# A change to a kernel

A Trainium2 kernel in raw Bass. Each change is traced through the code before it is run; then its result is given, and at the end why.

## The inputs

The reference program's inputs, by name, type and shape:

~~~text
x: float32 [1024, 512]
src: int32 [17408]
dst: int32 [17408]
L0_gnn_W: float32 [512, 512]
L0_gnn_b: float32 [512]
L0_gnn_diffusion_weights: float32 [4]
L0_ffn_Wg: float32 [512, 64]
L0_ffn_bg: float32 [64]
L0_ffn_W1: float32 [64, 512, 256]
L0_ffn_b1: float32 [64, 256]
L0_ffn_W2: float32 [64, 256, 512]
L0_ffn_b2: float32 [64, 512]
L0_ffn_gamma: float32 [512]
L0_ffn_beta: float32 [512]
L1_gnn_W1: float32 [512, 1024]
L1_gnn_att_src1: float32 [8, 128]
L1_gnn_att_dst1: float32 [8, 128]
L1_gnn_b1: float32 [1024]
L1_gnn_W2: float32 [1024, 512]
L1_gnn_att_src2: float32 [8, 64]
L1_gnn_att_dst2: float32 [8, 64]
L1_gnn_b2: float32 [512]
L1_ffn_Wr: float32 [512, 8]
L1_ffn_br: float32 [8]
L1_ffn_W1: float32 [8, 512, 256]
L1_ffn_b1: float32 [8, 256]
L1_ffn_W2: float32 [8, 256, 512]
L1_ffn_b2: float32 [8, 512]
~~~

## The kernel

This version passes the check below. Parts that the changes do not touch are left out, as marked.

~~~python
from contextlib import ExitStack
import concourse.bass as bass
from concourse import mybir
ALU = mybir.AluOpType
ACT = mybir.ActivationFunctionType
F32 = mybir.dt.float32
F32R = mybir.dt.float32r
BF16 = mybir.dt.bfloat16
F16 = mybir.dt.float16
I32 = mybir.dt.int32
U32 = mybir.dt.uint32
X = mybir.AxisListType.X
RMAX = bass.bass_isa.ReduceOp.max
P = 128
KIB = 1024
NEG = -1.0e30
LN_EPS = 1e-5
NEG_SLOPE = 0.2
def build(nc, ins, out):
    x_d, src_d, dst_d = ins["x"], ins["src"], ins["dst"]
    N, D = x_d.shape
    E = src_d.shape[0]
    NT = N // P
    KD = D // P
    STEPS = ins["L0_gnn_diffusion_weights"].shape[0] - 1
# ... lines 26 to 33 left out
    EC = 4
    EP = EC * P
    EQ = E // EP
    assert E % EP == 0 and EQ <= P and N == 8 * P
    ctx = ExitStack()
    with ctx:
        used = []
        def sem(name):
            used.append(nc.alloc_semaphore(name))
            return used[-1]
# ... lines 44 to 49 left out
        def place(name, shape, dt, at):
            return nc.alloc_sbuf_tensor_at(name, shape, dt, offset=BASE + at)
# ... lines 52 to 54 left out
        PS = ctx.enter_context(nc.psum_tensor("PS", [P, 8, 512], F32))
        x = place("x_res", [P, NT, D], F32, 0)
        xln = place("xln", [P, NT, D], F32, 16 * KIB)
        xT = place("xT", [P, KD, N], F32, 32 * KIB)
        CT = place("CT", [P, NT, N], F32, 48 * KIB)
        mask = place("mask", [P, NT, N], BF16, 80 * KIB)
        iota = place("iota", [P, N], F16, 96 * KIB)
        ident = place("ident", [P, P], F32, 98 * KIB)
        onesb = place("onesb", [P, P], BF16, 98 * KIB + 512)
        before = place("before", [P, P], BF16, 98 * KIB + 768)
        zerob = place("zerob", [P, 512], BF16, 99 * KIB)
        iotaf = place("iotaf", [P, NX0], F32, 100 * KIB)
        ones1 = place("ones1", [1, P], F32, 100 * KIB + 256)
        st = place("st", [P, NT, 6], F32, 101 * KIB)
        mv = place("mv", [P, NT, 2], F32, 101 * KIB + 256)
        ve = place("ve", [P, NT], F32, 101 * KIB + 320)
        sq = place("sq", [P, NT], F32, 101 * KIB + 352)
        rs = place("rs", [P, NT], F32, 101 * KIB + 384)
        tq = place("tq", [P, NT], F32, 101 * KIB + 416)
        rowsum = place("rowsum", [P, NT], F32, 101 * KIB + 448)
        rinv = place("rinv", [P, NT], F32, 101 * KIB + 480)
        wdiff = place("wdiff", [P, STEPS + 1], F32, 101 * KIB + 512)
        nmt = place("nmt", [P, NT], F32, 101 * KIB + 544)
        xs_dram = [nc.dram_tensor(f"xs{n}_scratch", (N * k + P, D), F32, kind="Internal").ap() for n, k in ((0, TOPK), (1, 1))]
        ys_dram = [nc.dram_tensor(f"ys{n}_scratch", (N * k + P, D), F32, kind="Internal").ap() for n, k in ((0, TOPK), (1, 1))]
        NB0 = NX0 + (N * TOPK) // (P + 1)
        NB1 = NX1 + (N - NX1) // P
        q_dram = [nc.dram_tensor(f"q{n}_scratch", (HEADS, N), F32, kind="Internal").ap() for n in (1, 2)]
        a_dram = [nc.dram_tensor(f"a{n}_scratch", (2 * HEADS, N), F32, kind="Internal").ap() for n in (1, 2)]
        def bcast(v, n):
            return v.rearrange("(o n) -> o n", o=1).to_broadcast([P, n])
# ... lines 86 to 91 left out
        def layernorm(name, src, xln, xT, loaded=None):
            s_stat, s_sqrt, s_tiles = sem(name + "_stat"), sem(name + "_sqrt"), sem(name + "_tiles")
            s_turned, s_moved = sem(name + "_turned"), sem(name + "_moved")
            s_chain = sem(name + "_chain")
            with nc.Block() as block:
                @block.vector
                def _(dve):
                    n = [0]
                    def link(ins):
                        n[0] += 1
                        ins.then_inc(s_chain, 1)
                        dve.wait_ge(s_chain, n[0])
                    if loaded is not None:
                        dve.wait_ge(loaded, 16)
                    for t in range(NT):
                        last = dve.bn_stats(st[:, t, :], src[:, t, :])
                    link(last)
                    for t in range(NT):
                        last = dve.bn_aggr(mv[:, t, :], st[:, t, :])
                    link(last)
                    dve.tensor_scalar(ve[:], mv[:, :, 1], LN_EPS, None, ALU.add).then_inc(s_stat, 1)
                    dve.wait_ge(s_sqrt, 1)
                    link(dve.reciprocal(tq[:], sq[:]))
                    link(dve.tensor_tensor(tq[:], tq[:], ve[:], ALU.mult))
                    link(dve.tensor_tensor(tq[:], tq[:], sq[:], ALU.add))
                    link(dve.tensor_scalar(tq[:], tq[:], 0.5, None, ALU.mult))
                    link(dve.reciprocal(rs[:], tq[:]))
                    for t in range(NT):
                        dve.tensor_scalar(xln[:, t, :], src[:, t, :], mv[:, t, 0:1], rs[:, t:t + 1],
                                          ALU.subtract, ALU.mult).then_inc(s_tiles, 1)
                @block.scalar
                def _(act):
                    act.wait_ge(s_stat, 1)
                    act.activation(sq[:], ve[:], ACT.Sqrt).then_inc(s_sqrt, 1)
                    for t in range(NT):
                        act.wait_ge(s_turned, t + 1)
                        act.copy(xT[:, :, t * P:(t + 1) * P],
                                 PS[:, t % 2, :].rearrange("p (k n) -> p k n", k=KD)).then_inc(s_moved, 1)
                @block.tensor
                def _(pe):
                    for t in range(NT):
# ... lines 133 to 135 left out
                        for k in range(KD):
                            last = pe.transpose(PS[:, t % 2, k * P:(k + 1) * P], xln[:, t, k * P:(k + 1) * P],
                                                ident[:])
                        last.then_inc(s_turned, 1)
# ... lines 140 to 144 left out
        tilf = place("tilf", [EQ, EP], F32, 122 * KIB)
        C = place("C", [P, NT, N], F32, 112 * KIB)
        adj = place("adj", [P, NT, N], F32R, 144 * KIB)
        oh_src = place("oh_src", [P, 2, EC, N], BF16, 176 * KIB)
# ... lines 149 to 155 stand in the diff
        qcol = place("qcol", [EQ, 2], F32, 206 * KIB + 160)
        act8 = place("act8", [EQ, 2, NT], F32, 206 * KIB + 192)
# ... lines 158 to 170 stand in the diff
                sp.dma_start(dstq[:], dst_d.rearrange("(q e) -> q e", e=EP)).then_inc(s_in_e, 16)
# ... lines 172 to 178 stand in the diff
                n = [0]
                def link(ins):
                    n[0] += 1
                    ins.then_inc(s_chp, 1)
                    pool.wait_ge(s_chp, n[0])
                pool.iota(iota[:], [[1, N]], 0, 0, allow_small_or_imprecise_dtypes=True)
                pool.iota(qcol[:, 0:1], [[0, 1]], 1, 1, allow_small_or_imprecise_dtypes=True)
                pool.iota(qcol[:, 1:2], [[0, 1]], EQ, -1, allow_small_or_imprecise_dtypes=True)
                pool.iota(iotaf[:], [[1, NX0]], 0, 0, allow_small_or_imprecise_dtypes=True)
# ... lines 188 to 193 stand in the diff
                pool.affine_select(ident[:], ident[:], [[1, P]], ALU.not_equal, 1.0, base=0,
                                   channel_multiplier=-1).then_inc(s_const, 1)
                pool.wait_ge(s_reach, 1)
# ... lines 197 to 204 stand in the diff
            def _(dve):
                n = [0]
                def link(ins):
                    n[0] += 1
                    ins.then_inc(s_chain, 1)
                    dve.wait_ge(s_chain, n[0])
# ... lines 211 to 219 left out
                link(dve.tensor_scalar(act8[:, 1, :], iotaf[0:EQ, 0:NT], tmm[:, 1:2], None, ALU.is_le))
                link(dve.tensor_tensor(act8[:, 0, :], act8[:, 0, :], act8[:, 1, :], ALU.mult))
                dve.tensor_scalar(reach[:, 0:NT], act8[:, 0, :], qcol[:, 0:1], None, ALU.mult)
                dve.tensor_scalar(reach[:, NT:2 * NT], act8[:, 0, :], qcol[:, 1:2], None,
# ... lines 224 to 229 stand in the diff
                link(dve.tensor_scalar(LO, LO, float(EQ - 1), None, ALU.min))
                link(dve.tensor_scalar(HI, LO, 1.0, None, ALU.add))
                link(dve.tensor_tensor(HI, HI, reachm[0:1, 0:NT], ALU.max))
                link(dve.tensor_tensor(CNT, HI, LO, ALU.subtract))
                link(dve.tensor_tensor_scan(END, CNT, CNT, 0.0, ALU.add, ALU.bypass))
                link(dve.tensor_tensor(BEG, END, CNT, ALU.subtract))
                link(dve.tensor_tensor(DEL, LO, BEG, ALU.subtract))
# ... lines 237 to 243 stand in the diff
                    shift = dve.value_load(rowi[0:1, 2, t:t + 1], min_val=-NT * EQ, max_val=EQ)
                    with dve.Fori(first, last) as u:
                        q = within(dve.snap(u + shift), 0, EQ - 1)
                        slot = within(dve.snap(u % 2), 0, 1)
                        dve.wait_ge(s_free, u + 1)
                        for c in range(EC):
                            dve.tensor_scalar(oh_src[:, bass.ds(slot, 1), c, :], iota[:],
                                              eT[:, 0, c, bass.ds(q, 1)], None, ALU.is_equal)
                            ins_ = dve.tensor_scalar(oh_dst[:, bass.ds(slot, 1), c, :],
# ... lines 253 to 287 stand in the diff
                pe.wait_ge(s_eflt, 1)
                for a, e in enumerate((srcf, dstf)):
                    for c in range(EC):
                        last = pe.transpose(PS[:, 0, (EC * a + c) * EQ:(EC * a + c + 1) * EQ],
                                            e[:, c * P:(c + 1) * P], ident[0:EQ, 0:EQ])
                last.then_inc(s_eturn, 1)
# ... lines 294 to 304 stand in the diff
                        slot = within(pe.snap(u % 2), 0, 1)
                        pe.wait_ge(s_hot, u + 1)
                        for c in range(EC):
                            for h in range(2):
                                mm = pe.matmul(PS[:, 2 * (t % 2) + h, :], oh_dst[:, bass.ds(slot, 1), c, :],
                                               oh_src[:, bass.ds(slot, 1), c, h * 512:(h + 1) * 512],
                                               start=False, stop=False)
                        mm.then_inc(s_free, 1)
# ... lines 313 to 328 stand in the diff
        least1 = place("least1", [P, 2, N], F32, 192 * KIB)
        cur = place("cur", [P, 2, D], F32, 202 * KIB)
        phase()
        s_sum, s_cur, s_hi, s_lo, s_acc = (sem("gnn_" + k) for k in ("sum", "cur", "hi", "lo", "acc"))
        s_chain = sem("gnn_chain")
        s_one, s_ln, s_none, s_log = (sem("gnn_" + k) for k in ("one", "ln", "none", "log"))
# ... lines 335 to 341 stand in the diff
                    pool.tensor_scalar(least1[:, s % 2, :], CT[:, s, :], 1.0, None, ALU.max).then_inc(s_one, 1)
                    pool.tensor_scalar(CT[:, s, :], CT[:, s, :], 0.0, NEG, ALU.is_equal, ALU.mult
# ... lines 344 to 387 stand in the diff
                def link(ins):
                    n_link[0] += 1
                    ins.then_inc(s_chain, 1)
                    dve.wait_ge(s_chain, n_link[0])
                def logs(s):
                    dve.wait_ge(s_ln, s + 1)
# ... lines 394 to 421 stand in the diff
        def routing(name, X0, K, logits_w, bias_d, b2_d, flat, NB, xs, xln, xT, sb, prefetch):
            s_w, s_log, s_logm, s_exp, s_pick = (sem(f"{name}_{k}") for k in ("w", "logits", "moved", "exp", "pick"))
            s_rank, s_pos, s_jt, s_sc, s_behind = (sem(f"{name}_{k}") for k in ("rank", "pos", "jtab", "scattered", "behind"))
            s_chain, s_lead, s_gate = sem(name + "_chain"), sem(name + "_lead"), sem(name + "_gate")
            s_sw = sem(name + "_sw")
            s_tw, s_twm, s_ready = sem(name + "_tw"), sem(name + "_twm"), sem(name + "_ready")
# ... lines 428 to 432 left out
            jtab, c0, c1, own, owni, start, starti = (
                sb[k] for k in ("jtab", "c0", "c1", "own", "owni", "start", "starti"))
# ... lines 435 to 437 left out
            with nc.Block() as block:
                @block.sync
                def _(sp):
                    sp.dma_start(wg[:], logits_w.rearrange("(k p) n -> p k n", p=P)).then_inc(s_w, 16)
                    sp.dma_start(bg[:], bcast(bias_d, X0)).then_inc(s_w, 16)
                    sp.dma_start(b2s[:], b2_d).then_inc(s_w, 16)
                    prefetch(sp)
                    sp.dma_start(xs[N * K:N * K + P, :], xln[:, 0, :]).then_inc(s_behind, 16)
                    sp.wait_ge(s_behind, 16)
                @block.gpsimd
                def _(pool):
                    pool.iota(jtab[:], [[1, NO], [0, X0]], 0, 0, allow_small_or_imprecise_dtypes=True).then_inc(s_jt, 1)
                    pool.wait_ge(s_pos, 1)
                    for t in range(NT):
                        for k in range(K):
                            pool.indirect_dma_start(xs, bass.IndirectOffsetOnAxis(posi[:, t, k:k + 1], 0),
                                                    xln[:, t, :], None).then_inc(s_sc, 16)
                    pool.wait_ge(s_sc, 16 * NT * K)
                @block.tensor
                def _(pe):
                    pe.wait_ge(s_w, 48)
                    for t in range(NT):
                        if t >= 2:
                            pe.wait_ge(s_logm, t - 1)
                        for k in range(KD):
                            mm = pe.matmul(PS[:, t % 2, 0:X0], xT[:, k, t * P:(t + 1) * P], wg[:, k, :],
                                           start=(k == 0), stop=(k == KD - 1))
# ... lines 465 to 474 left out
                    for t in range(NT):
                        mm = pe.transpose(PS[0:X0, 6 + t // 4, (t % 4) * P:(t % 4 + 1) * P], sw[:, t, :], ident[:])
                    mm.then_inc(s_tw, 1)
                @block.scalar
                def _(act):
# ... lines 480 to 482 left out
                    for t in range(NT if K > 1 else 0):
                        act.wait_ge(s_ready, t + 1)
                        act.activation(lg[:, t, :], lg[:, t, :], ACT.Exp, bias=nm[:, t:t + 1],
                                       accum_out=sm[:, t:t + 1]).then_inc(s_exp, 1)
                    act.wait_ge(s_tw, 1)
                    act.copy(swT[:], PS[0:X0, 6:8, :].rearrange("p a n -> p (a n)")).then_inc(s_twm, 1)
                @block.vector
                def _(dve):
                    n = [0]
                    def link(ins):
                        n[0] += 1
                        ins.then_inc(s_chain, 1)
                        dve.wait_ge(s_chain, n[0])
                    dve.wait_ge(s_w, 48)
                    for t in range(NT):
# ... lines 498 to 504 left out
                        dve.tensor_scalar(nm[:, t:t + 1], nm[:, t:t + 1], -1.0, None, ALU.mult).then_inc(s_ready, 1)
# ... lines 506 to 518 left out
                    last = dve.tensor_tensor(M[:].rearrange("p t k e -> p (t k) e"),
# ... lines 520 to 555 left out
                    if K > 1:
                        for t in range(NT):
                            last = dve.tensor_scalar(top[:, t, :], top[:, t, :], rm[:, t:t + 1], None, ALU.mult)
                        link(last)
                        for t in range(NT):
                            last = dve.tensor_scalar(sw[:, t, :], M[:, t, 0, :], top[:, t, 0:1], None, ALU.mult)
                        link(last)
                        for t in range(NT):
                            last = dve.scalar_tensor_tensor(sw[:, t, :], M[:, t, 1, :], top[:, t, 1:2], sw[:, t, :],
                                                            ALU.mult, ALU.add)
                        last.then_inc(s_sw, 1)
# ... lines 567 to 571 left out
                    rows = cnt if flat else more
# ... lines 573 to 666 left out
        def attention_vectors(pool):
            s_wc, s_att, s_prod = [sem("v_w0"), sem("v_w1")], sem("v_att"), sem("v_prod")
# ... lines 669 to 676 left out
            for i, (W_d, src, dst, v, k, c) in enumerate(parts):
# ... lines 678 to 687 left out
                for a in range(2):
                    pool.tensor_tensor(prod[:], wc[:, i % 2, :], attc[:, a, :], ALU.mult).then_inc(s_prod, 1)
# ... lines 690 to 704 left out
        def experts(tag, blocks, table, W1_d, W2_d, b1_d, xs, ys, rows, loop, s_w, fetched, owner=None,
# ... lines 706 to 708 left out
            s_clear = sem(tag + "_clear")
# ... lines 710 to 728 left out
            with nc.Block() as block:
# ... lines 730 to 787 left out
                def _(act):
# ... lines 789 to 791 left out
                    def body(e, g, j, last):
# ... lines 793 to 795 left out
                        for c in range(HC):
                            a = act.activation(hT[:, j % 2, c, :], PS[:, 2 + j % 2, c * P:(c + 1) * P], ACT.Relu,
                                               bias=b1T[:, c, col])
# ... lines 799 to 821 left out
                def _(dve):
                    def turned(e, j):
# ... lines 824 to 827 left out
                    def moved(e, g, j):
# ... lines 829 to 856 left out
        s_t, s_tm, s_h, s_hm, s_y, s_ym = (sem("x1_" + k) for k in ("t", "tm", "h", "hm", "y", "ym"))
        with nc.Block() as block:
# ... lines 859 to 901 left out
            def _(act):
                def body(j):
                    e = act.value_load(owni[0:1, bass.ds(j, 1)], min_val=0, max_val=NX0 - 1)
                    act.wait_ge(s_h, j + 1)
                    for c in range(HC):
                        a = act.activation(hT[:, 0, c, :], PS[:, 2, c * P:(c + 1) * P], ACT.Relu,
                                           bias=b1T[:, c, bass.ds(e, 1)])
# ... lines 909 to 924 left out
        s_yb, s_gb = [sem(f"c0_yb{j}") for j in range(4)], sem("c0_gb")
        s_bias, s_sum, s_stat, s_sqrt, s_chain = (sem("c0_" + k) for k in ("bias", "sum", "stat", "sqrt", "chain"))
        s_scale, s_norm, s_beta, s_scaled = (sem("c0_" + k) for k in ("scale", "norm", "beta", "scaled"))
        with nc.Block() as block:
            @block.sync
            def _(sp):
                sp.dma_start(gamma[:], bcast(ins["L0_ffn_gamma"], D)).then_inc(s_gb, 16)
                sp.dma_start(beta[:], bcast(ins["L0_ffn_beta"], D)).then_inc(s_gb, 16)
            @block.gpsimd
            def _(pool):
                for t in range(NT):
                    if t >= 4:
                        pool.wait_ge(s_sum, t - 3)
# ... lines 938 to 944 left out
            def _(pe):
                for t in range(NT):
                    if t >= 4:
                        pe.wait_ge(s_sum, t - 3)
# ... lines 949 to 951 left out
            def _(act):
                act.wait_ge(s_stat, 1)
                act.activation(sq[:], ve[:], ACT.Sqrt).then_inc(s_sqrt, 1)
                act.wait_ge(s_scale, 1)
                for t in range(NT):
                    act.activation(o0[:, t, :], o0[:, t, :], ACT.Identity, bias=shift[:, t:t + 1],
                                   scale=rs[:, t:t + 1]).then_inc(s_norm, 1)
            @block.vector
            def _(dve):
                n = [0]
                def link(ins):
                    n[0] += 1
                    ins.then_inc(s_chain, 1)
                    dve.wait_ge(s_chain, n[0])
                top = r0["top"]
                for t in range(NT):
# ... lines 968 to 972 left out
                    dve.scalar_tensor_tensor(o0[:, t, :], yb[:, t % 4, 1, :], top[:, t, 1:2], o0[:, t, :],
                                             ALU.mult, ALU.add).then_inc(s_sum, 1)
                    dve.wait_ge(s_sum, t + 1)
                    link(dve.bn_stats(st[:, t, :], o0[:, t, :]))
                    last = dve.bn_aggr(mv[:, t, :], st[:, t, :])
                link(last)
                dve.tensor_scalar(ve[:], mv[:, :, 1], LN_EPS, None, ALU.add).then_inc(s_stat, 1)
                dve.wait_ge(s_sqrt, 1)
# ... lines 981 to 985 left out
                dve.scalar_tensor_tensor(shift[:], mv[:, :, 0], -1.0, rs[:], ALU.mult, ALU.mult).then_inc(s_scale, 1)
                dve.wait_ge(s_gb, 32)
                dve.wait_ge(s_beta, NT)
                for t in range(NT + 1):
                    if t < NT:
                        dve.wait_ge(s_norm, t + 1)
                        dve.tensor_tensor(o0[:, t, :], o0[:, t, :], gamma[:], ALU.mult).then_inc(s_scaled, 1)
                    if t:
                        dve.wait_ge(s_scaled, t)
                        last = dve.tensor_tensor(x[:, t - 1, :], x[:, t - 1, :], o0[:, t - 1, :], ALU.add)
# ... lines 996 to 1009 left out
        masked = place("masked", [P, N], F32, 106 * KIB)
# ... lines 1011 to 1017 left out
        def attend(tag, KI, CH, xT, W, W_d, v, h, bias_d, adr, qdr, final):
            F = HEADS * CH
            FH = F // 2
            PER = min(512 // (CH + 1), 4)
            NBK = -(-NT // PER)
            SLOPE = 1 / NEG_SLOPE
            PAIRS = HEADS * NT
            RELU, ASB = wide(4), wide(6)
# ... lines 1026 to 1030 left out
            if final:
                bias = place(tag + "_bias", [P, F], F32, 16 * KIB)
# ... lines 1033 to 1035 left out
            s_in, s_w = [sem(f"{tag}_rows{j}") for j in range(2)], [sem(f"{tag}_w{j}") for j in range(2)]
            s_a, s_am, s_row, s_b, s_bm, s_h, s_hm, s_ones, s_as, s_max, s_q, s_qc, s_qrow = (
                sem(f"{tag}_{k}") for k in ("a", "am", "row", "b", "bm", "h", "hm", "ones", "as", "max", "q", "qc",
                                            "qrow"))
            s_bias, s_relu, s_sum, s_all, s_exp, s_O, s_ev, s_tr, s_xm, s_chain = (
                sem(f"{tag}_{k}") for k in ("bias", "relu", "sum", "scores", "exp", "O", "ev", "tr", "xm", "chain"))
            s_oT, s_z, s_ze, s_ln = (sem(f"{tag}_{k}") for k in ("oT", "z", "ze", "ln"))
            with nc.Block() as block:
                @block.sync
                def _(sp):
# ... lines 1046 to 1054 left out
                    for hd in range(HEADS):
                        if hd >= 2:
                            sp.wait_ge(s_exp, NT * (hd - 1))
                        sp.dma_start(adb[:, hd % 2, :], bcast(adr[HEADS + hd], N)).then_inc(s_in[hd % 2], 16)
# ... lines 1059 to 1062 left out
                        sp.dma_start(qb[:, hd % 2, :], bcast(qdr[hd], N)).then_inc(s_in[hd % 2], 16)
                        if final and hd == 4:
                            sp.wait_ge(s_hm, 2 * NT)
                            sp.dma_start(bias[:], bcast(bias_d, F)).then_inc(s_bias, 16)
# ... lines 1067 to 1069 left out
                def _(pool):
                    pool.memset(h[:, :, :, CH:CH + 1], 1.0).then_inc(s_ones, 1)
                    for k in range(PAIRS):
# ... lines 1073 to 1076 left out
                        pool.tensor_tensor(am[:, k % RING, :], CT[:, s, :], qb[:, hd % 2, :], ALU.add
                                           ).then_inc(s_sum, 1)
                @block.scalar
                def _(act):
                    def relu(k):
# ... lines 1082 to 1085 left out
                        act.activation(RELU, adb[:, hd % 2, :], ACT.Relu, bias=ab[:, s, hd:hd + 1]
                                       ).then_inc(s_relu, 1)
                    def exp(k):
# ... lines 1089 to 1091 left out
                        act.activation(PT[:, k % PR, :], am[:, k % RING, :], ACT.Exp, bias=as02[:, s, hd:hd + 1],
                                       scale=1 - NEG_SLOPE).then_inc(s_exp, 1)
                    def moved(hd):
                        act.wait_ge(s_O, NT * hd + NT)
                        wait(act, s_tr, hd)
                        act.copy(oT[:], PS[0:CH + 1, 0:2, :].rearrange("p a n -> p (a n)")).then_inc(s_oT, 1)
                    def out(hd, half):
                        act.wait_ge(s_tr, 2 * hd + half + 1)
                        act.activation(x2T[:, hd, half * 512:(half + 1) * 512], PS[:, 3, :], ACT.Relu,
                                       bias=b1T2[:, hd:hd + 1]).then_inc(s_xm, 1)
                    def h_moved(half, t, bank):
                        act.wait_ge(s_h, half * NT + t + 1)
                        act.copy(h[:, t, half * HEADS // 2:(half + 1) * HEADS // 2, 0:CH],
                                 PS[:, bank, 0:FH].rearrange("p (h c) -> p h c", c=CH)).then_inc(s_hm, 1)
                    act.wait_ge(s_a, 1)
                    act.copy(aTs[:], PS[0:2 * HEADS, 4:6, :].rearrange("p a n -> p (a n)")).then_inc(s_am, 1)
# ... lines 1108 to 1113 left out
                    for k in range(PAIRS):
# ... lines 1115 to 1120 left out
                        if final and s == 1 and hd:
                            moved(hd - 1)
# ... lines 1123 to 1130 left out
                    else:
                        moved(HEADS - 1)
                        for t in range(NT):
                            act.wait_ge(s_z, t + 1)
                            act.activation(zt[:, t % 2, :], zo[:, t, :], ACT.Exp, bias=nmt[:, t:t + 1],
                                           accum_out=sq[:, t:t + 1]).then_inc(s_ze, 1)
                            act.wait_ge(s_ze, t + 1)
                        act.activation(ve[:], sq[:], ACT.Ln).then_inc(s_ln, 1)
                @block.vector
                def _(dve):
                    def link(ins, n, s=s_chain):
                        ins.then_inc(s, 1)
                        dve.wait_ge(s, n)
                    def maxed(hd, t):
                        if t == 0:
# ... lines 1146 to 1152 stand in the diff
                        a_dst = ab[:, :, HEADS + hd:HEADS + hd + 1].rearrange("p t o -> p (t o)")
                        link(dve.tensor_tensor(zx[:], mrow[:, hd % 2, :], a_dst, ALU.add), 3 * hd + 1, s_qc)
                        link(dve.scalar_tensor_tensor(zx[:], zx[:], SLOPE, zx[:], ALU.mult, ALU.max), 3 * hd + 2, s_qc)
                        link(dve.tensor_tensor(zx[:], a_dst, zx[:], ALU.subtract), 3 * hd + 3, s_qc)
                        wait(dve, s_qrow, 16 * (hd - 1))
                        dve.tensor_scalar(q4[:, hd % 2, :], zx[:], 1 / (SLOPE - 1), None, ALU.mult).then_inc(s_q, 1)
                    def counted(k):
                        dve.wait_ge(s_sum, k + 1)
                        dve.wait_ge(s_relu, k + 1)
                        dve.tensor_tensor(am[:, k % RING, :], RELU, am[:, k % RING, :], ALU.add).then_inc(s_all, 1)
                    def normed(hd):
# ... lines 1164 to 1171 left out
                        link(dve.reciprocal(rd[:, 0:NBK * PER], dn[:, 0:NBK * PER]), 2 * hd + 2)
                        scale = rd[:, 0:NBK * PER].rearrange("p (b t) -> p b t", t=PER).unsqueeze(3).to_broadcast(
# ... lines 1174 to 1179 left out
                        dve.tensor_tensor(dst.rearrange("p (b t) c -> p b t c", t=PER), O[:, :, :, 0:CH], scale,
                                          ALU.mult).then_inc(s_ev, 1)
# ... lines 1182 to 1184 left out
                    dve.tensor_scalar(as02[:], ab[:, :, 0:HEADS], NEG_SLOPE, None, ALU.mult).then_inc(s_bm, 1)
# ... lines 1186 to 1201 left out
                    if final:
# ... lines 1203 to 1205 left out
                        for t in range(NT):
                            n += 2
                            link(dve.tensor_tensor(zo[:, t, :], zo[:, t, :], bias[:], ALU.add), n - 1)
                            link(dve.tensor_reduce(dn[:, 0:1], zo[:, t, :], X, ALU.max), n)
                            dve.tensor_scalar(nmt[:, t:t + 1], dn[:, 0:1], -1.0, None, ALU.mult).then_inc(s_z, 1)
                            dve.wait_ge(s_z, t + 1)
                        dve.wait_ge(s_ln, 1)
                        link(dve.tensor_tensor(ve[:], ve[:], nmt[:], ALU.subtract), n + 1)
                        for t in range(NT):
                            last = dve.scalar_tensor_tensor(x[:, t, :], zo[:, t, :], ve[:, t:t + 1], x[:, t, :],
                                                            ALU.subtract, ALU.add)
                        link(last, n + 2)
                @block.tensor
                def _(pe):
                    for half in range(2):
                        for k in range(KI):
                            mm = pe.matmul(PS[0:2 * HEADS, 4 + half, :], v[:, k, :], xT[:, k, half * 512:(half + 1) * 512],
# ... lines 1223 to 1225 left out
                    for t in range(NT):
                        mm = pe.transpose(PS[:, 3, t * 2 * HEADS:(t + 1) * 2 * HEADS], aTs[:, t * P:(t + 1) * P],
                                          ident[0:2 * HEADS, 0:2 * HEADS])
# ... lines 1229 to 1261 left out
                    def rows(hd, moved):
                        pe.wait_ge(s_oT, hd + 1)
                        wait(pe, s_ev, hd)
                        wait(pe, s_hm, NT + moved)
# ... lines 1266 to 1269 left out
                    def turned(hd, half, moved):
                        pe.wait_ge(s_ev, hd + 1)
                        wait(pe, s_xm, 2 * hd + half)
                        pe.wait_ge(s_hm, NT + moved)
# ... lines 1274 to 1338 left out
        s_zb, s_bias, s_sum, s_add, s_out = [sem(f"f_zb{t}") for t in range(NT)], sem("f_bias"), sem("f_sum"), sem("f_add"), sem("f_out")
        with nc.Block() as block:
# ... lines 1341 to 1357 left out
            def _(dve):
                for t in range(NT):
                    dve.wait_ge(s_zb[t], 16)
                    dve.wait_ge(s_bias, t + 1)
                    dve.tensor_tensor(zb[:, t, :], zb[:, t, :], PS[:, t, :], ALU.add).then_inc(s_sum, 1)
                    dve.wait_ge(s_sum, t + 1)
                    dve.scalar_tensor_tensor(x[:, t, :], zb[:, t, :], r1["gate"][:, t:t + 1], x[:, t, :],
                                             ALU.mult, ALU.add).then_inc(s_add, 1)
# ... lines 1366 to 1383 left out
~~~

## The check

Each version is built for the chip and then run in the instruction-level simulator with its race detector on. The run must end, and the outputs must be finite and agree with the reference within bounds. A version can fail by a data race, a semaphore race, a deadlock, NaN or inf, wrong values, a read of memory that it has not written, or a refusal by the build. The simulator fills memory that was never written with NaN and refuses most reads of bytes that still belong to an earlier tile.

## Change 1, to the kernel above

~~~diff
--- before.py
+++ after.py
@@ -149,7 +149,9 @@
         oh_dst = place("oh_dst", [P, 2, EC, P], BF16, 202 * KIB)
         eT = place("eT", [P, 2, EC, EQ], F32, 204 * KIB)
         W0 = place("W0", [P, KD, D], F32, 192 * KIB)
-        b0 = place("b0", [P, D], F32, 200 * KIB)
+        b0 = place("b0", [1, D], F32, 200 * KIB)
+        nmr = place("nmr", [P, NT], F32, 206 * KIB + 640)
+        far = place("far", [P, 1], F32, 206 * KIB + 672)
         reach = place("reach", [EQ, 2 * NT], F32, 206 * KIB)
         reachm = place("reachm", [EQ, 2 * NT], F32, 206 * KIB + 64)
         tmm = place("tmm", [EQ, 2], F32, 206 * KIB + 128)
@@ -158,13 +160,21 @@
         rows = place("rows", [1, 6, NT], F32, 206 * KIB + 256)
         rowi = place("rowi", [1, 3, NT], I32, 206 * KIB + 512)
         both = place("both", [P, 2, N], F32, 176 * KIB)
+        sgn = place("sgn", [P, NT, N], BF16, 160 * KIB)
+        hi_x = place("hi_x", [P, NT, D], F32R, 16 * KIB)
+        lo_x = place("lo_x", [P, KD, N], F32R, 32 * KIB)
+        def by_tile(a, t):
+            return a[:, :, t * P:(t + 1) * P]
         s_in_x, s_in_e, s_in_w = lasting("in_x"), lasting("in_edges"), lasting("in_w")
         phase()
         s_const, s_eflt, s_eturn, s_eT = sem("const"), sem("edges_float"), sem("edges_turned"), sem("eT_ready")
         s_reach, s_reachm, s_range = sem("reach"), sem("reach_max"), sem("range_ready")
         s_free, s_hot, s_tile, s_C = sem("onehot_free"), sem("onehot_ready"), sem("C_summed"), sem("C_moved")
-        s_ctt, s_ctm, s_both, s_adj = sem("CT_turned"), sem("CT_moved"), sem("both_ready"), sem("adj_moved")
+        s_ctt, s_both, s_adj = sem("CT_turned"), sem("both_ready"), sem("adj_moved")
         s_chain, s_chp = sem("prep_chain"), sem("prep_chain_pool")
+        s_stat, s_sqrt, s_rs, s_norm = (sem("ln0_" + k) for k in ("stat", "sqrt", "rs", "norm"))
+        s_xt, s_xtm, s_h0, s_hi0, s_lo0 = (sem("h0_" + k) for k in ("turned", "moved", "sum", "hi", "lo"))
+        s_mask, s_sgn = sem("mask_ready"), sem("signs_ready")
         with nc.Block() as block:
             @block.sync
             def _(sp):
@@ -172,7 +182,7 @@
                 sp.dma_start(srcq[:], src_d.rearrange("(q e) -> q e", e=EP)).then_inc(s_in_e, 16)
                 sp.dma_start(x[:], x_d.rearrange("(t p) d -> p t d", p=P)).then_inc(s_in_x, 16)
                 sp.dma_start(W0[:], ins["L0_gnn_W"].rearrange("(k p) n -> p k n", p=P)).then_inc(s_in_w, 16)
-                sp.dma_start(b0[:], bcast(ins["L0_gnn_b"], D)).then_inc(s_in_w, 16)
+                sp.dma_start(b0[:], ins["L0_gnn_b"].rearrange("(o n) -> o n", o=1)).then_inc(s_in_w, 16)
                 sp.dma_start(wdiff[:], bcast(ins["L0_gnn_diffusion_weights"], STEPS + 1)).then_inc(s_in_w, 16)
             @block.gpsimd
             def _(pool):
@@ -188,6 +198,7 @@
                 pool.memset(onesb[:], 1.0)
                 pool.memset(ones1[:], 1.0)
                 pool.memset(zerob[:], 0.0)
+                pool.memset(far[:], -NEG)
                 pool.memset(ident[:], 0.0)
                 link(pool.memset(before[:], 1.0))
                 pool.affine_select(before[:], before[:], [[1, P]], ALU.is_gt, 0.0, base=0, channel_multiplier=-1)
@@ -197,8 +208,7 @@
                 pool.partition_all_reduce(reachm[:], reach[:], EQ, RMAX).then_inc(s_reachm, 1)
                 for t in range(NT):
                     own = slice(t * P, (t + 1) * P)
-                    pool.wait_ge(s_C, t + 1)
-                    link(pool.tensor_scalar(mask[:, t, :], C[:, t, :], 0.0, NEG, ALU.is_equal, ALU.mult))
+                    pool.wait_ge(s_mask, t + 1)
                     link(pool.affine_select(mask[:, t, own], mask[:, t, own], [[1, P]], ALU.not_equal, 0.0, base=0,
                                             channel_multiplier=-1))
             @block.vector
@@ -224,6 +234,10 @@
                                   ALU.mult).then_inc(s_reach, 1)
                 dve.wait_ge(s_eturn, 1)
                 dve.tensor_copy(eT[:].rearrange("p a c q -> p (a c q)"), PS[:, 0, 0:2 * EC * EQ]).then_inc(s_eT, 1)
+                dve.wait_ge(s_in_x, 16)
+                for t in range(NT):
+                    last = dve.bn_stats(st[:, t, :], x[:, t, :])
+                link(last)
                 dve.wait_ge(s_reachm, 1)
                 LO, HI, CNT, END, BEG, DEL = (rows[:, k, :] for k in range(6))
                 link(dve.tensor_scalar(LO, reachm[0:1, NT:2 * NT], -1.0, float(EQ), ALU.mult, ALU.add))
@@ -237,7 +251,24 @@
                 dve.tensor_copy(rowi[:, 0, :], BEG)
                 dve.tensor_copy(rowi[:, 1, :], END)
                 dve.tensor_copy(rowi[:, 2, :], DEL).then_inc(s_range, 1)
+                for t in range(NT):
+                    last = dve.bn_aggr(mv[:, t, :], st[:, t, :])
+                link(last)
+                dve.tensor_scalar(ve[:], mv[:, :, 1], LN_EPS, None, ALU.add).then_inc(s_stat, 1)
                 dve.wait_ge(s_range, 1)
+                def scales():
+                    dve.wait_ge(s_sqrt, 1)
+                    link(dve.reciprocal(tq[:], sq[:]))
+                    link(dve.tensor_tensor(tq[:], tq[:], ve[:], ALU.mult))
+                    link(dve.tensor_tensor(tq[:], tq[:], sq[:], ALU.add))
+                    link(dve.tensor_scalar(tq[:], tq[:], 0.5, None, ALU.mult))
+                    link(dve.reciprocal(rs[:], tq[:]))
+                    dve.scalar_tensor_tensor(nmr[:], mv[:, :, 0], -1.0, rs[:], ALU.mult, ALU.mult).then_inc(s_rs, 1)
+                def remainder(t):
+                    dve.wait_ge(s_hi0, t + 1)
+                    dve.tensor_tensor(by_tile(lo_x, t), PS[:, 5, :].rearrange("p (k n) -> p k n", k=KD),
+                                      hi_x[:, t, :].bitcast(F32).rearrange("p (k n) -> p k n", k=KD), ALU.subtract
+                                      ).then_inc(s_lo0, 1)
                 for t in range(NT):
                     first = dve.value_load(rowi[0:1, 0, t:t + 1], min_val=0, max_val=NT * EQ)
                     last = dve.value_load(rowi[0:1, 1, t:t + 1], min_val=1, max_val=NT * EQ)
@@ -253,35 +284,58 @@
                                                      iota[:, t * P:(t + 1) * P],
                                                      eT[:, 1, c, bass.ds(q, 1)], None, ALU.is_equal)
                         ins_.then_inc(s_hot, 1)
+                    if t == 0:
+                        scales()
+                    else:
+                        remainder(t - 1)
+                remainder(NT - 1)
+                dve.wait_ge(s_sgn, NT)
                 for i in range(NT):
                     own = slice(i * P, (i + 1) * P)
-                    dve.wait_ge(s_ctt, i + 1)
                     if i >= 2:
                         dve.wait_ge(s_adj, i - 1)
-                    if i == 0:
-                        dve.wait_ge(s_C, NT)
-                    link(dve.tensor_tensor(both[:, i % 2, :], C[:, i, :],
-                                           PS[:, 4 + 2 * (i % 2):6 + 2 * (i % 2), :].rearrange("p a n -> p (a n)"),
-                                           ALU.add))
-                    link(dve.tensor_scalar(both[:, i % 2, :], both[:, i % 2, :], 1.0, None, ALU.min, ALU.add,
-                                           accum_out=rowsum[:, i:i + 1]))
+                    link(dve.scalar_tensor_tensor(both[:, i % 2, :], C[:, i, :], 1.0, sgn[:, i, :], ALU.min, ALU.max))
                     dve.tensor_tensor(both[:, i % 2, own], both[:, i % 2, own], ident[:],
                                       ALU.add).then_inc(s_both, 1)
-                    dve.wait_ge(s_ctm, i + 1)
                     dve.tensor_tensor(CT[:, i, own], CT[:, i, own], ident[:], ALU.add)
-                link(dve.tensor_scalar(rowsum[:], rowsum[:], 1.0, 1.0, ALU.add, ALU.max))
+                dve.wait_ge(s_adj, NT)
+                link(dve.tensor_scalar(rowsum[:], rowsum[:], 1.0, None, ALU.max))
                 link(dve.reciprocal(rinv[:], rowsum[:]))
             @block.scalar
             def _(act):
+                def turned_x(t):
+                    act.wait_ge(s_xt, t + 1)
+                    act.copy(by_tile(xT, t), PS[:, 4, :].rearrange("p (k n) -> p k n", k=KD)).then_inc(s_xtm, 1)
+                def turned_C(t):
+                    act.wait_ge(s_ctt, t + 1)
+                    PC = PS[:, 6:8, :].rearrange("p a (i n) -> p (a i) n", n=P)
+                    act.copy(by_tile(CT, t), PC)
+                    act.activation(by_tile(sgn, t), PC, ACT.Sign).then_inc(s_sgn, 1)
+                act.wait_ge(s_stat, 1)
+                act.activation(sq[:], ve[:], ACT.Sqrt).then_inc(s_sqrt, 1)
+                act.wait_ge(s_rs, 1)
+                for t in range(NT):
+                    act.activation(xln[:, t, :], x[:, t, :], ACT.Identity, bias=nmr[:, t:t + 1],
+                                   scale=rs[:, t:t + 1]).then_inc(s_norm, 1)
                 for t in range(NT):
                     act.wait_ge(s_tile, t + 1)
                     act.copy(C[:, t, :], PS[:, 2 * (t % 2):2 * (t % 2) + 2, :].rearrange("p a n -> p (a n)")
                              ).then_inc(s_C, 1)
+                    act.activation(mask[:, t, :], PS[:, 2 * (t % 2):2 * (t % 2) + 2, :].rearrange("p a n -> p (a n)"),
+                                   ACT.Relu, bias=far[:], scale=NEG).then_inc(s_mask, 1)
+                    if t == 0:
+                        turned_x(0)
+                    else:
+                        turned_C(t - 1)
+                    if t + 1 < NT:
+                        turned_x(t + 1)
+                    act.wait_ge(s_h0, t + 1)
+                    act.copy(hi_x[:, t, :], PS[:, 5, :]).then_inc(s_hi0, 1)
+                turned_C(NT - 1)
                 for i in range(NT):
                     act.wait_ge(s_both, i + 1)
-                    act.copy(CT[:, i, :], PS[:, 4 + 2 * (i % 2):6 + 2 * (i % 2), :].rearrange("p a n -> p (a n)")
-                             ).then_inc(s_ctm, 1)
-                    act.copy(adj[:, i, :], both[:, i % 2, :]).then_inc(s_adj, 1)
+                    act.activation(adj[:, i, :], both[:, i % 2, :], ACT.Copy, accum_out=rowsum[:, i:i + 1]
+                                   ).then_inc(s_adj, 1)
             @block.tensor
             def _(pe):
                 pe.wait_ge(s_const, 1)
@@ -294,11 +348,36 @@
                 pe.wait_ge(s_eT, 1)
                 pe.wait_ge(s_range, 1)
                 pe.sem_inc(s_free, 2)
+                def turn_x(t):
+                    pe.wait_ge(s_norm, t + 1)
+                    if t:
+                        pe.wait_ge(s_xtm, t)
+                    for k in range(KD):
+                        mm = pe.transpose(PS[:, 4, k * P:(k + 1) * P], xln[:, t, k * P:(k + 1) * P], ident[:])
+                    mm.then_inc(s_xt, 1)
+                def turn_C(t):
+                    pe.wait_ge(s_C, t + 1)
+                    if t:
+                        pe.wait_ge(s_sgn, t)
+                    for i in range(NT):
+                        mm = pe.transpose(PS[:, 6 + i // 4, (i % 4) * P:(i % 4 + 1) * P], C[:, t, i * P:(i + 1) * P],
+                                          ident[:])
+                    mm.then_inc(s_ctt, 1)
+                def first_h(t):
+                    pe.wait_ge(s_xtm, t + 1)
+                    if t:
+                        pe.wait_ge(s_hi0, t)
+                        pe.wait_ge(s_lo0, t)
+                    else:
+                        pe.wait_ge(s_in_w, 48)
+                    for k in range(KD):
+                        pe.matmul(PS[:, 5, :], xT[:, k, t * P:(t + 1) * P], W0[:, k, :], start=(k == 0), stop=False)
+                    pe.matmul(PS[:, 5, :], ones1[:], b0[:], start=False, stop=True).then_inc(s_h0, 1)
                 for t in range(NT):
                     first = pe.value_load(rowi[0:1, 0, t:t + 1], min_val=0, max_val=NT * EQ)
                     last = pe.value_load(rowi[0:1, 1, t:t + 1], min_val=1, max_val=NT * EQ)
                     if t >= 2:
-                        pe.wait_ge(s_C, t - 1)
+                        pe.wait_ge(s_mask, t - 1)
                     for h in range(2):
                         pe.matmul(PS[:, 2 * (t % 2) + h, :], onesb[:], zerob[:], start=True, stop=False)
                     with pe.Fori(first, last) as u:
@@ -313,16 +392,15 @@
                     for h in range(2):
                         mm = pe.matmul(PS[:, 2 * (t % 2) + h, :], onesb[:], zerob[:], start=False, stop=True)
                     mm.then_inc(s_tile, 1)
-                pe.wait_ge(s_C, NT)
-                for i in range(NT):
-                    if i >= 2:
-                        pe.wait_ge(s_ctm, i - 1)
-                    for j in range(NT):
-                        mm = pe.transpose(PS[:, 4 + 2 * (i % 2) + j // 4, (j % 4) * P:(j % 4 + 1) * P],
-                                          C[:, j, i * P:(i + 1) * P], ident[:])
-                    mm.then_inc(s_ctt, 1)
+                    if t == 0:
+                        turn_x(0)
+                    else:
+                        turn_C(t - 1)
+                    if t + 1 < NT:
+                        turn_x(t + 1)
+                    first_h(t)
+                turn_C(NT - 1)
         phase()
-        layernorm("ln0", x, xln, xT, loaded=s_in_x)
         hi = [place("hi0", [P, NT, D], F32R, 112 * KIB), place("hi1", [P, NT, D], F32R, 16 * KIB)]
         lo = [place("lo0", [P, NT, D], F32R, 128 * KIB), place("lo1", [P, NT, D], F32R, 32 * KIB)]
         acc = place("acc", [P, NT, D], F32, 176 * KIB)
@@ -335,7 +413,6 @@
         with nc.Block() as block:
             @block.gpsimd
             def _(pool):
-                pool.wait_ge(s_cur, NT)
                 for s in range(NT):
                     if s >= 2:
                         pool.wait_ge(s_log, s - 1)
@@ -344,44 +421,37 @@
                                        ).then_inc(s_none, 1)
             @block.tensor
             def _(pe):
-                for i in range(STEPS + 1):
-                    if i:
-                        pe.wait_ge(s_lo, NT * i)
-                        pe.wait_ge(s_hi, NT * i)
-                    else:
-                        pe.wait_ge(s_in_w, 48)
-                    for t in range(NT):
-                        n = i * NT + t
+                for i in range(1, STEPS + 1):
+                    if i > 1:
+                        pe.wait_ge(s_lo, NT * (i - 1))
+                        pe.wait_ge(s_hi, NT * (i - 1))
+                    for t in range(NT):
+                        n = (i - 1) * NT + t
                         if n >= 2:
                             pe.wait_ge(s_cur, n - 1)
-                        if i == 0:
-                            for k in range(KD):
-                                mm = pe.matmul(PS[:, n % 2, :], xT[:, k, t * P:(t + 1) * P], W0[:, k, :],
-                                               start=(k == 0), stop=(k == KD - 1))
-                        else:
-                            for j in range(NT):
-                                for part in (hi, lo):
-                                    mm = pe.matmul(PS[:, n % 2, :], adj[:, j, t * P:(t + 1) * P],
-                                                   part[(i + 1) % 2][:, j, :], start=(j == 0 and part is hi),
-                                                   stop=(j == NT - 1 and part is lo))
+                        for j in range(NT):
+                            low = by_tile(lo_x, j) if i == 1 else lo[i % 2][:, j, :]
+                            for part, rows in ((0, hi[i % 2][:, j, :]), (1, low)):
+                                mm = pe.matmul(PS[:, n % 2, :], adj[:, j, t * P:(t + 1) * P], rows,
+                                               start=(j == 0 and part == 0), stop=(j == NT - 1 and part == 1))
                         mm.then_inc(s_sum, 1)
             @block.scalar
             def _(act):
-                for i in range(STEPS + 1):
-                    for t in range(NT):
-                        n = i * NT + t
-                        if i:
-                            act.wait_ge(s_sum, n + 1)
-                            if n >= 2:
-                                act.wait_ge(s_acc, n - 1)
-                            act.activation(cur[:, n % 2, :], PS[:, n % 2, :], ACT.Copy,
-                                           scale=rinv[:, t:t + 1]).then_inc(s_cur, 1)
+                for i in range(1, STEPS + 1):
+                    for t in range(NT):
+                        n = (i - 1) * NT + t
+                        act.wait_ge(s_sum, n + 1)
+                        if n >= 2:
+                            act.wait_ge(s_acc, n - 1)
+                        act.activation(cur[:, n % 2, :], PS[:, n % 2, :], ACT.Copy,
+                                       scale=rinv[:, t:t + 1]).then_inc(s_cur, 1)
                         act.wait_ge(s_cur, n + 1)
-                        if n >= 10 and (n - 10) % 3 == 0:
-                            s = (n - 10) // 3
+                        if n >= 2 and (n - 2) % 3 == 0:
+                            s = (n - 2) // 3
                             act.wait_ge(s_one, s + 1)
                             act.activation(least1[:, s % 2, :], least1[:, s % 2, :], ACT.Ln).then_inc(s_ln, 1)
-                        act.copy(hi[i % 2][:, t, :], cur[:, n % 2, :]).then_inc(s_hi, 1)
+                        if i < STEPS:
+                            act.copy(hi[(i + 1) % 2][:, t, :], cur[:, n % 2, :]).then_inc(s_hi, 1)
             @block.vector
             def _(dve):
                 n_link = [0]
@@ -394,28 +464,27 @@
                     dve.wait_ge(s_none, s + 1)
                     dve.scalar_tensor_tensor(CT[:, s, :], least1[:, s % 2, :], 1 / (1 - NEG_SLOPE), CT[:, s, :],
                                              ALU.mult, ALU.add).then_inc(s_log, 1)
-                for i in range(STEPS + 1):
-                    for t in range(NT):
-                        n = i * NT + t
-                        if n >= 11 and (n - 11) % 3 == 0:
-                            logs((n - 11) // 3)
-                        if i == 0:
-                            dve.wait_ge(s_sum, n + 1)
-                            dve.tensor_tensor(cur[:, n % 2, :], PS[:, n % 2, :], b0[:], ALU.add
-                                              ).then_inc(s_cur, 1)
-                            dve.wait_ge(s_cur, n + 1)
-                            link(dve.tensor_scalar(acc[:, t, :], cur[:, n % 2, :], wdiff[:, 0:1], None, ALU.mult))
-                        else:
-                            dve.wait_ge(s_cur, n + 1)
-                            link(dve.scalar_tensor_tensor(acc[:, t, :], cur[:, n % 2, :], wdiff[:, i:i + 1],
-                                                          acc[:, t, :], ALU.mult, ALU.add))
-                        dve.wait_ge(s_hi, n + 1)
-                        dve.tensor_tensor(lo[i % 2][:, t, :], cur[:, n % 2, :], hi[i % 2][:, t, :].bitcast(F32),
-                                          ALU.subtract).then_inc(s_lo, 1)
+                for i in range(1, STEPS + 1):
+                    for t in range(NT):
+                        n = (i - 1) * NT + t
+                        if n >= 3 and n % 3 == 0:
+                            logs((n - 3) // 3)
+                        if i == 1:
+                            link(dve.tensor_scalar(acc[:, t, :], hi_x[:, t, :].bitcast(F32), wdiff[:, 0:1], None,
+                                                   ALU.mult))
+                            own = acc[:, t, :].rearrange("p (k n) -> p k n", k=KD)
+                            link(dve.scalar_tensor_tensor(own, by_tile(lo_x, t).bitcast(F32), wdiff[:, 0:1], own,
+                                                          ALU.mult, ALU.add))
+                        dve.wait_ge(s_cur, n + 1)
+                        link(dve.scalar_tensor_tensor(acc[:, t, :], cur[:, n % 2, :], wdiff[:, i:i + 1],
+                                                      acc[:, t, :], ALU.mult, ALU.add))
                         if i == STEPS:
                             dve.scalar_tensor_tensor(x[:, t, :], acc[:, t, :], 0.0, x[:, t, :], ALU.max, ALU.add
                                                      ).then_inc(s_acc, 1)
                         else:
+                            dve.wait_ge(s_hi, n + 1)
+                            dve.tensor_tensor(lo[(i + 1) % 2][:, t, :], cur[:, n % 2, :],
+                                              hi[(i + 1) % 2][:, t, :].bitcast(F32), ALU.subtract).then_inc(s_lo, 1)
                             dve.wait_ge(s_lo, n + 1)
                             dve.sem_inc(s_acc, 1)
                 logs(NT - 1)
@@ -1146,7 +1215,7 @@
                             dve.wait_ge(s_as, hd + 1)
                         wait(dve, s_max, NT * hd + t)
                         dve.memset(spare[:, t:t + 1], 0.0)
-                        dve.tensor_tensor_reduce(masked[:], ASB, mask[:, t, :], 1.0, -3.0e38, ALU.add, ALU.max,
+                        dve.tensor_tensor_reduce(masked[:], ASB, mask[:, t, :], 1.0, -3.0e38, ALU.subtract, ALU.max,
                                                  mrow[:, hd % 2, t:t + 1]).then_inc(s_max, 1)
                     def q(hd):
                         dve.wait_ge(s_max, NT * hd + NT)
~~~

### Trace

1. The diff, hunk by hunk.
   - Places: `b0` becomes [1, D]. New: `nmr`, `far`, `sgn` (160 KiB, BF16), `hi_x` (16 KiB), `lo_x` (32 KiB).
   - Semaphores: `s_ctm` goes; the `ln0_*`, `h0_*`, `s_mask` and `s_sgn` sets arrive.
   - Pool: memset of `far`; the mask now comes from ScalarE.
   - VectorE: LayerNorm statistics, `scales`, `remainder`, and a new `both`.
   - ScalarE: xln, C, mask, xT, CT, sgn, hi_x, and adj with `accum_out`.
   - TensorE: `turn_x` (bank 4), `turn_C` (banks 6, 7) and `first_h` (bank 5) between count tiles (banks 0-3).
   - The separate layernorm goes. The GNN loop starts at i=1 with renumbered n. The maximum uses `ALU.subtract`.

2. Small places. `rowi` ends at 512+96=608; `nmr` is 640..672 and `far` 672..676. `rows` ends at 448. No overlap.
   `far` is written before `link(pool.memset(before[:], 1.0))` and `s_const`. ScalarE reads it after `s_tile`, which follows TensorE's wait on `s_const`. `ones1` is covered by the same `s_const` wait.

3. Does `sgn` collide with `adj`? adj[:, i] starts at 144+4i KiB, and sgn[:, i] at 160+2i.
   - adj 4 covers sgn 0, 1, and its write waits `s_both` 5.
   - adj 5 covers sgn 2, 3 at count 6; adj 6 covers sgn 4, 5 at count 7.
   - adj 7 covers sgn 6, 7 at count 8.
   Each `s_both` follows the linked read of sgn i, so every overwritten slice has already been read.

4. Does `both` (176..184) overwrite `oh_src` in use? VectorE first executes `dve.wait_ge(s_sgn, NT)`. Count 8 needs turn_C(7), issued after all one-hot matmuls, which complete in program order according to the Trainium skill's TensorE page. The same wait covers C and CT: the copy to CT precedes the Sign activation on ScalarE, whose queue is strict FIFO. Ordered.

5. Aliases of xln and xT. hi_x[t] replaces xln[t] after `s_h0` t+1, which follows `s_xtm` t+1 and so the transpose that read xln[t]. lo_x tile t replaces xT tile t after `s_hi0` t+1, hence after first_h(t) has read it. Layout: `by_tile` gives [P, 4, 128], flattening to 512 in feature order. The reads match.

6. Deadlock, first trip. VectorE's t=0 one-hots need only `s_free`, then scales() waits `s_sqrt`, which ScalarE gives after `s_stat`. `s_rs` releases eight norms. TensorE finishes tile 0, runs turn_x(0), and turn_x(1) waits `s_xtm` 1. ScalarE does C 0, mask 0, turned_x(0), turned_x(1), then waits `s_h0` 1. first_h(0) needs `s_xtm` 1 and `s_in_w` 48, and there are three DMAs of 16.
   Trip t=1: the loop ends, turn_C(0) needs `s_C` 1, turn_x(2) needs `s_xtm` 2, and first_h(1) needs `s_hi0` 1 and `s_lo0` 1. remainder(0) follows VectorE's t=1 loop, whose `s_free` counts come before first_h(1). No cycle.
   Trip t=7: turn_C(6), no turn_x, first_h(7) with `s_xtm` 8 already reached at t=6. Then turn_C(7) waits `s_C` 8 and `s_sgn` 7, both given before ScalarE blocks. The orders agree to the end.

7. PSUM banks. Banks 0-3: reuse waits `s_mask` t-1, after both ScalarE reads. Bank 4: `s_xtm` t. Bank 5: ScalarE reads, then VectorE after `s_hi0`, and TensorE waits for both. Banks 6, 7: `s_sgn` t. Bank 0's early transposes end before `s_eT`. No two engines meet in a bank.
   Each new group's first matmul has start=True in its own bank, so the open counts are undisturbed.

8. Transpose indexing. turn_C(t) puts C[t*P+n, i*P+p] in block i, which is CT[:, i, t*P+n]. The rearranged banks 6:8 yield eight such blocks. Right.

9. VectorE LayerNorm chain. bn_stats is linked before bn_aggr, bn_aggr is linked before `ve`, `rs` is linked before `nmr`, and `s_rs` gates ScalarE. x is waited for through `s_in_x`. The value x*rs - mean*rs matches.

10. Mask values. Relu(-1e30*C + 1e30) gives 1e30 at C=0, exactly 0 at C=1, and 0 above. Pool clears the diagonal after `s_mask` t+1. `ASB - mask` then equals the former addition of -1e30. Sign and operation changed together.

11. Adjacency values. max(min(C, 1), sign(CT)) equals min(C+CT, 1) for counts. ident is added before the accumulated copy, so the row sum already holds the former +1, and the final `1.0, None, ALU.max` drops exactly that. VectorE waits `s_adj` 8 before reading it. Reuse of `both` waits `s_adj` i-1. Equivalent.

12. GNN hazards. Previously Pool waited `s_cur` NT because least1 (192..200) covers W0. W0 is now read only in the earlier block, so the removed wait has no object left.
    At i=1 TensorE reads hi[1], the same bytes as hi_x, written in the previous block, and lo_x explicitly. The outputs go to hi[0], lo[0]. At i=2 t=0 ScalarE writes hi[1] after `s_sum` 17, when the last i=1 matmul is done, and VectorE writes lo[1] only behind that. VectorE's i=1 reads of hi_x and lo_x precede it: `s_lo` reaches 8 before TensorE starts i=2.
    At i=3 the waits are `s_hi` and `s_lo` 16, and i=1, 2 supply 8 each.

13. Renumbered logs. The old schedule covers eight slices only with STEPS=3 (n 10..31). The new n runs 0..23: Ln at 2, 5, ..., 23 gives s=0..7; `logs` at 3, ..., 21 gives 0..6, and logs(7) follows. Pool s=2 waits `s_log` 1, given at n=3, before ScalarE needs `s_one` 3 at n=8. Complete.

14. cur slots. ScalarE waits `s_acc` n-1. VectorE raises it after `s_lo` n+1, behind `s_hi` n+1; in the last step after the x update, whose acc input was linked after reading cur. acc at t is first written at i=1 from w0*(hi+lo), each write linked. wdiff was covered by `s_in_w` 48 in the earlier chain.

15. Builder questions. The new forms include Copy with `accum_out`, Sign out of PSUM, and a moving operand shaped [P, 4, 128] against a flat output. Engines and memories are legal: 512 columns, one PSUM tensor input for VectorE, `lo_x` written as F32R. The Trainium skill gives ScalarE an accumulator output whichever table is read. `phase()` now runs twice with no block between; its body is left out.

16. Forecast: no printed line leads to a fault. The riskiest new access is adj 4..7 over sgn, closed by `act.wait_ge(s_both, i + 1)`. The remaining risk is a builder refusal of a new operand form.

Verdict before the run: it passes the check (chance of passing: 82 in 100).

### Result

The version read memory that it had not written, or went out of bounds.

~~~text
RuntimeError: Attempt to read data for sbuf tensor hi1_2676 (id: 56) accessed memory that's potentially conflicting with
  - hi_x_95 (line 51, 
~~~

## Trying a fix

The message refuses a read of `hi1_2676`, id 56, because its bytes potentially conflict with `hi_x_95`. The numbers 2676 and 56 belong to the tensor being read; 95 and line 51 belong to the earlier one. The text is cut there. ScalarE fills `hi_x` at 16 KiB in the preparation block. `hi[1]` is another handle on those bytes, first written at i=2. At i=1 the line `for part, rows in ((0, hi[i % 2][:, j, :]), (1, low)):` makes TensorE read `hi[1]`. Step 12 took equal bytes for enough. The repair must read through the handle that wrote, as `low` already does with `lo_x`. Selecting it at the matmul leaves the values and the later ping-pong alone. VectorE's i=1 reads already name `hi_x` and `lo_x`; no other printed GNN read has this slip.

~~~diff
--- before.py
+++ after.py
@@ -432,5 +432,6 @@
                         for j in range(NT):
                             low = by_tile(lo_x, j) if i == 1 else lo[i % 2][:, j, :]
-                            for part, rows in ((0, hi[i % 2][:, j, :]), (1, low)):
+                            high = hi_x[:, j, :] if i == 1 else hi[i % 2][:, j, :]
+                            for part, rows in ((0, high), (1, low)):
                                 mm = pe.matmul(PS[:, n % 2, :], adj[:, j, t * P:(t + 1) * P], rows,
                                                start=(j == 0 and part == 0), stop=(j == NT - 1 and part == 1))
~~~

At i=1 both moving operands now name the tensors that own the bytes. At i=2 TensorE reads `hi[0]` and `lo[0]`, written at i=1, and at i=3 `hi[1]` and `lo[1]`, written at i=2. No space or semaphore count changes. The first fault could hide another: the [P, 4, 128] operand from `lo_x` is executed only after it, and later phases have not been shown to run. The waits recounted for them hold, so a pass is likely. Chance of passing: 83 in 100.

The patched version passed the check.

The run confirms that the refused read is gone and that the `[P, 4, 128]` operand and the later phases pass too; the patched version was not run on a chip. `high` names `hi_x` over the same bytes, with the same shape and dtype, so the program does what it did before and only the check's complaint ends. No wait is added, no overlap or part of the change given up. No other printed place needs mending.

## Why change 1 failed

The rule comes from the check: most reads of bytes that still belong to an earlier tile are refused when made under another name. Before the change, i = 1 read `part[(i + 1) % 2]`, that is `hi[0]`, which the i = 0 copy had written under that same name. By the code, only the checker objects; a chip would read the intended data (not run).

The trace in hindsight. Step 12 held the fault and passed it, without asking under which name the bytes were written. The GNN loop no longer has i = 0, and `hi[(i + 1) % 2]` is `hi[0]` at i = 1, so no printed line writes `hi1` before i = 2. The same change reads `hi_x` by name on VectorE, in `hi_x[:, t, :].bitcast(F32)`, and picks `lo_x` by name for the low half, so the one `hi` operand stood out.

Step 15 looked for the remaining risk in operand forms, which the patched version ran without complaint. Step 16 said that no printed line leads to a fault, which is false: the `rows` operand of the i = 1 matmul does. It named adj over sgn as the riskiest access, but each adj slice is written under its own name before it is read.

Step 12 also misstates a count: at i = 2, t = 0 the new n is 8, so ScalarE waits for `s_sum` 9, not 17, which belongs to the old numbering. The ordering drawn from it still holds, because the ninth group follows all the i = 1 matmuls.

To carry over. Where two tensor names are placed on the same bytes, as when a change gives a moved producer a new name, check that every read uses the name under which those bytes were last written; equal address, shape and dtype do not satisfy this simulator.
